# A change to a kernel

A Trainium2 kernel in raw Bass. Each change is traced through the code before it is run; then its result is given, and at the end why.

## The inputs

From the reference program:

~~~python
kernel_name = 'mk_xattn_ffn_d4_seqx_r8_913e8e'
~~~

The reference program's inputs, by name, type and shape:

~~~text
x: float32 [8, 256, 128]
ctx_1024: float32 [8, 64, 128]
L0_xattn_Wq: float32 [128, 128]
L0_xattn_Wkv: float32 [128, 16]
L0_xattn_Wo: float32 [128, 128]
L0_ffn_norm_g: float32 [128]
L0_ffn_norm_b: float32 [128]
L0_ffn_slot_g: float32 [128]
L0_ffn_slot_b: float32 [128]
L0_ffn_scale: float32 [1]
L0_ffn_slot_embeds: float32 [16, 64, 128]
L0_ffn_Wg: float32 [16, 128, 256]
L0_ffn_bg: float32 [16, 256]
L0_ffn_Wu: float32 [16, 128, 256]
L0_ffn_bu: float32 [16, 256]
L0_ffn_Wd: float32 [16, 256, 128]
L0_ffn_bd: float32 [16, 128]
L1_xattn_w_sim: float32 [384]
L1_xattn_b_sim: float32 [1]
L1_xattn_W_qv: float32 [512, 128]
L1_xattn_b_qv: float32 [128]
L1_ffn_gate_w: float32 [64, 128]
L1_ffn_gate_bias: float32 [64]
L1_ffn_Wg: float32 [64, 88, 128]
L1_ffn_Wu: float32 [64, 88, 128]
L1_ffn_Wd: float32 [64, 128, 88]
L1_ffn_Sg: float32 [176, 128]
L1_ffn_Su: float32 [176, 128]
L1_ffn_Sd: float32 [128, 176]
L2_xattn_Wq_w: float32 [128, 128]
L2_xattn_Wq_b: float32 [128]
L2_xattn_Wk_w: float32 [128, 128]
L2_xattn_Wk_b: float32 [128]
L2_xattn_Wv_w: float32 [128, 128]
L2_xattn_Wv_b: float32 [128]
L2_ffn_router_w: float32 [8, 128]
L2_ffn_w1: float32 [128, 1536]
L2_ffn_w2: float32 [1536, 128]
L3_xattn_Wk: float32 [128, 128]
L3_xattn_Wv: float32 [128, 128]
L3_xattn_bv: float32 [128]
L3_xattn_Wq: float32 [128, 128]
L3_xattn_bq: float32 [128]
L3_xattn_Wo: float32 [128, 128]
L3_xattn_bo: float32 [128]
L3_ffn_w1: float32 [512, 128]
L3_ffn_conv_w: float32 [512, 1, 3]
L3_ffn_conv_b: float32 [512]
L3_ffn_w2: float32 [128, 512]
~~~

## The kernel

This version passes the check below. Parts that the changes do not touch are left out, as marked.

~~~python
from contextlib import ExitStack
import concourse.bass as bass
from concourse import mybir
ALU = mybir.AluOpType
ACT = mybir.ActivationFunctionType
AX = mybir.AxisListType
F32 = mybir.dt.float32
BF16 = mybir.dt.bfloat16
F32R = mybir.dt.float32r
P = 128
B, N, D = 8, 256, 128
C = 64
T = B * N
NT = T // P
TB = N // P
# ... lines 16 to 40 left out
def build_program(nc, A, out):
    with ExitStack() as ctx:
        def sb(name, shape, dt=F32):
            return ctx.enter_context(nc.sbuf_tensor(name, shape, dt))
        def sem(name):
            return ctx.enter_context(nc.semaphore(name))
        psum = ctx.enter_context(nc.psum_tensor("psum", [P, 8, 512], F32))
        X = sb("X", [P, NT, D])
# ... lines 49 to 51 left out
        ident = sb("ident", [P, P])
# ... lines 53 to 56 left out
        scal = sb("scal", [P, 2])
        stats = sb("stats", [P, NT, 6])
        mv = sb("mv", [P, NT, 2])
        veps = sb("veps", [P, NT])
        rstd = sb("rstd", [P, NT])
# ... lines 62 to 68 stand in the diff
        wv0 = sb("wv0", [P, HD])
        wo0 = sb("wo0", [P, D])
        headmask = sb("headmask", [P, H0])
        seT = sb("seT", [P, ES])
        w1f = seT[:, 0:HID3]
# ... lines 74 to 96 left out
        xpad = xw[:, 0:2 * B * (N + 2)].rearrange("p (h t) -> p h t", h=2)
# ... lines 98 to 103 left out
        def carve(*shape, dt=F32):
            n = 1
            for k in shape:
                n *= k
            words = n if dt == F32 else (n + 1) // 2
            v = arena[:, taken[0]:taken[0] + words]
            taken[0] += words
            assert taken[0] <= ARENA, taken[0]
            if dt != F32:
                v = v.bitcast(dt)
            if len(shape) == 2:
                v = v.rearrange("p (a b) -> p a b", a=shape[0])
            elif len(shape) == 3:
                v = v.rearrange("p (a b c) -> p a b c", a=shape[0], b=shape[1])
            elif len(shape) == 4:
                v = v.rearrange("p (a b c d) -> p a b c d", a=shape[0], b=shape[1], c=shape[2])
            return v
        def bank(k):
            return psum[:, k, :]
# ... lines 123 to 143 left out
        taken[0] = eo_from
        eo = carve(NC0, B, D + 1)
        nmA = carve(NT)
        rinvA = carve(NT)
# ... lines 148 to 155 stand in the diff
        recB = carve(4, 2)
        taken[0] = at_experts
        eoT = carve(B, 2, S0)
        gel = carve(2, 512)
# ... lines 160 to 163 left out
        simT = carve(B // 2, N)
# ... lines 165 to 171 left out
        aT = carve(B // 2, N)
# ... lines 173 to 175 left out
        bt = carve(N)
        btn = carve(N)
# ... lines 178 to 297 left out
        et_sb = sem("et_sb")
        av_ready = sem("av_ready")
        y_ready = sem("y_ready")
        yT_ready = sem("yT_ready")
# ... lines 302 to 315 stand in the diff
        slots_mm = sem("slots_mm")
        slots_sb = sem("slots_sb")
        eg_ready = sem("eg_ready")
        eu_ready = sem("eu_ready")
# ... lines 320 to 365 left out
        down_done = sem("down_done")
        o1_done = sem("o1_done")
        ffn_tp = sem("ffn_tp")
        qk2_mm = sem("qk2_mm")
# ... lines 370 to 376 stand in the diff
        c3_mm = sem("c3_mm")
        c3_sb = sem("c3_sb")
        o2_sb = sem("o2_sb")
        wsum_done = sem("wsum_done")
# ... lines 381 to 400 left out
        def wide(ap, *shape):
            return ap.broadcast_to([P, *shape])
# ... lines 403 to 415 left out
        def logit_part(b, c0, n):
            return PT[:, c0:c0 + n, N * b:N * b + N]
# ... lines 418 to 423 left out
        def w2part(c, part):
            return w2all[:, c, P * part:P * part + P]
# ... lines 426 to 429 left out
        def padded(half, g):
            return xpad[:, half, :].rearrange("p (b n) -> p b n", b=B)[:, 2 * g:2 * g + 2, 1:N + 1]
# ... lines 432 to 434 left out
        def _(sp):
            xt = A["x"].rearrange("(t p) d -> p t d", p=P)
            for g in range(NG):
                sp.dma_start(X[:, 4 * g:4 * g + 4, :], xt[:, 4 * g:4 * g + 4, :]).then_inc(x_in[g], 16)
# ... lines 439 to 490 left out
            for g in range(NG):
                sp.wait_ge(x_done, 7 * NT + 4 * g + 4)
                sp.dma_start(ot[:, 4 * g:4 * g + 4, :], X[:, 4 * g:4 * g + 4, :]).then_inc(out_done, 16)
            sp.wait_ge(out_done, 16 * NG)
        @block.gpsimd
        def _(pool):
            step = [0]
            def then(ins):
                step[0] += 1
                ins.then_inc(pool_step, 1)
# ... lines 501 to 507 stand in the diff
                                    pattern=[[-1, P]], channel_multiplier=1))
            pool.memset(headmask[:, :], 1.0)
            then(pool.memset(ltmask[:, :, :], 1.0))
            then(pool.affine_select(out=headmask[:, :], in_=headmask[:, :], compare_op=ALU.is_ge, fill=0.0, base=0,
# ... lines 512 to 519 left out
            pool.tensor_copy(identb[:, :], ident[:, :]).then_inc(consts, 1)
            def ln_power(L, g):
                s = slice(4 * g, 4 * g + 4)
                pool.wait_ge(ln_var, NG * L + g + 1)
                if L != 1:
                    pool.tensor_tensor(rstd[:, s], veps[:, s], neghalf[:, s], ALU.pow).then_inc(ln_rstd, 1)
                    if applied_behind(L, g):
# ... lines 527 to 529 left out
                        then(pool.tensor_tensor(xn[:, s, :], X[:, s, :], wide(mv[:, s, 0:1], 4, D), ALU.subtract))
                        pool.tensor_tensor(xn[:, s, :], xn[:, s, :], wide(rstd[:, s].unsqueeze(2), 4, D), ALU.mult).then_inc(ln_xn, 1)
# ... lines 532 to 535 left out
                then(pool.tensor_tensor(rstd[:, s], rstd[:, s], epst[:, s], ALU.add))
# ... lines 537 to 601 left out
            def quantised_norm():
                def scaled(g):
                    s = slice(4 * g, 4 * g + 4)
                    pool.wait_ge(qi_done, 2 * g + 1)
                    pool.tensor_tensor(qa[:, s, :], xn[:, s, :], wide(qs3[:, s].unsqueeze(2), 4, D), ALU.mult).then_inc(ln_rstd, 1)
                for g in range(NG):
# ... lines 608 to 610 left out
                    then(pool.tensor_tensor(xn[:, s, :], X[:, s, :], wide(mv[:, s, 0:1], 4, D), ALU.subtract))
                    if g == 1:
                        scaled(0)
                    pool.tensor_tensor(xn[:, s, :], xn[:, s, :], wide(rstd[:, s].unsqueeze(2), 4, D), ALU.mult).then_inc(ln_xn, 1)
# ... lines 615 to 617 left out
            for L in range(LAYERS):
                if L == 7:
# ... lines 620 to 622 left out
                    pool.memset(edges[:, :, :, N + 1:N + 2].bitcast(F32), 0.0)
# ... lines 624 to 628 left out
                if L == 0:
                    pool.wait_ge(krep_done, 1)
                    for b in range(1, B, 2):
                        pool.tensor_tensor(kbd[:, b], wide(krep[:, b * C:(b + 1) * C].unsqueeze(1), H0, C),
                                           wide(headmask[:, :].unsqueeze(2), H0, C), ALU.mult).then_inc(kbd_done[1], 1)
                    pool.wait_ge(se_var, 1)
                    pool.tensor_tensor(srstd[:, 1, :], srstd[:, 0, :], neghalf[:, 0:ES // P], ALU.pow).then_inc(se_rstd, 1)
                if L == 1:
                    def shifted(n):
                        b, j = n // 4, n % 4
                        pool.wait_ge(row_sb, b + 1)
                        part = logit_part(b, 2 * j, 2)
                        pool.tensor_tensor(part, part, wide(row[:, :].unsqueeze(1), 2, N), ALU.subtract).then_inc(pt_shifted, 1)
                    for k in range(4 * B):
                        pool.wait_ge(brec_done, k + 1)
                        pool.tensor_tensor(qb[:, k % 4], qb[:, k % 4], wide(recB[:, k % 4].unsqueeze(2), 2, N), ALU.mult)\
# ... lines 645 to 652 left out
                if L == 2:
                    pool.wait_ge(ln_xn, NG * L + NG)
                    pool.tensor_tensor(X[:, :, :], X[:, :, :], wide(rows[:, ROW["qv1_b"], :].unsqueeze(1), NT, D), ALU.add)\
# ... lines 656 to 665 left out
                if L == 4:
# ... lines 667 to 669 left out
                    for part in range(3):
                        last = pool.affine_select(out=per_expert, in_=per_expert, compare_op=ALU.not_equal, fill=1.0, base=-E2 * part,
                                                  pattern=[[-1, E2], [0, P // 4]], channel_multiplier=1)
                        if part < 2:
# ... lines 674 to 678 left out
                if L == 6:
                    pool.wait_ge(ln_xn, NG * L + NG)
                    pool.tensor_tensor(X[:, :, :], X[:, :, :], wide(rows[:, ROW["o3_b"], :].unsqueeze(1), NT, D), ALU.add)\
# ... lines 682 to 686 left out
        def _(act):
            def copy(dst, src):
                return act.activation(dst, src, ACT.Copy)
            def load_table(func):
                act.activation(unused[:, :], epst[:, 0:1], func)
            def ln_evac_group(L, g):
                act.wait_ge(ln_tp, NG * L + g + 1)
                dst = xnT[:, 512 * g:512 * g + 512]
                if L == 1:
                    ins = act.activation(dst, bank(6 + g % 2), ACT.Identity, scale=cols[:, COL["norm_g"]:COL["norm_g"] + 1],
                                         bias=cols[:, COL["norm_b"]:COL["norm_b"] + 1])
                else:
                    ins = copy(dst, bank(6 + g % 2))
# ... lines 700 to 704 left out
            copy(krep, bank(0)).then_inc(krep_done, 1)
            act.wait_ge(consts, 1)
            vps = psum[:, 1, 0:B * HD].rearrange("p (b d) -> p b d", b=B)
            copy(vaug[0:C, :, 0, 0:HD], vps[0:C])
            copy(vaug[C:P, :, 1, 0:HD], vps[C:P]).then_inc(vaug_done, 1)
            ln_evac(0)
            for g in range(NG):
                act.wait_ge(q_mm, g + 1)
                act.activation(qT[:, 512 * g:512 * g + 512], bank(2 + g), ACT.Copy, scale=float(HD) ** -0.5).then_inc(q_sb, 1)
            for t in range(NT + 3):
                if t >= 3:
# ... lines 716 to 719 left out
                    copy(y0T[:, u % 2, :], psum[:, 7, 256:384]).then_inc(yT_sb, 1)
                if 1 <= t <= NT:
# ... lines 722 to 725 left out
                    copy(simET[:, u % 2, :], psum[:, 4:6, :].rearrange("p a n -> p (a n)")).then_inc(et_sb, 1)
                if t < NT:
# ... lines 728 to 730 left out
                    act.activation(simE[:, t % 2, :], simS[:, t % 2].rearrange("p h k -> p (h k)"), ACT.Exp).then_inc(exp_done, 1)
                if t == NT:
                    act.wait_ge(se_n, 2)
                    for g in range(2):
                        act.wait_ge(se_tp, g + 1)
                        act.activation(seT[:, 512 * g:512 * g + 512], bank(g), ACT.Identity, scale=slot_gs[:, 0:1], bias=slot_gs[:, 1:2])\
                            .then_inc(se_T, 1)
# ... lines 738 to 771 stand in the diff
                if q >= 8 and q % 4 == 0:
                    combine_exp(q // 4 - 2, 1)
                if q % 4 == 3 and q < 4 * B:
                    row_evac(q // 4)
# ... lines 776 to 779 left out
            def gate_up0_high(n, i, k, f):
# ... lines 781 to 783 left out
                copy(wgu_pair(f, 0), egu_part(k, f)).then_inc(wgu_hi, 1)
# ... lines 785 to 796 left out
            def eo_low(c):
                act.wait_ge(eoT_tp[0], c + 1)
                copy(eo[:, bass.ds(c, 1), 0:4, 0:D].rearrange("p a b o -> p (a b) o"), bank(6).rearrange("p (b o) -> p b o", o=D)).then_inc(eo_tok[0], 1)
# ... lines 800 to 824 left out
            load_table(ACT.Exp)
# ... lines 826 to 829 left out
            for q in range(B // 2):
# ... lines 831 to 833 left out
                for r in range(2):
                    own = slice(C * r, C * r + C)
                    last = act.activation(simT[own, q, :], psum[own, q, N * r:N * r + N], ACT.Identity, bias=dw2T[own, q:q + 1])
                last.then_inc(simT_sb, 1)
            for hf in range(2):
                act.wait_ge(sim_sub, hf + 1)
                act.activation(e1[:, 8 * hf:8 * hf + 8, :], s1[:, 8 * hf:8 * hf + 8, :], ACT.Exp).then_inc(sim_exp, 1)
            act.wait_ge(bt_max, 1)
            act.activation(bt[0:B, :], psum[0:B, 7, 0:N], ACT.Exp, bias=bsm[0:B, 0:1], accum_out=bsm[0:B, 1:2]).then_inc(bt_exp, 1)
            for hf in range(2):
                act.wait_ge(aT_tp, hf + 1)
                copy(aT[:, 2 * hf:2 * hf + 2, :], bank(2 + hf).rearrange("p (q n) -> p q n", q=2)).then_inc(aT_sb, 1)
            act.wait_ge(bt_tp, 2)
            copy(btT.rearrange("p (b w) -> p b w", b=B)[:, :, 0:2 * B:B],
                 psum[:, 7, 256:256 + TB * B].rearrange("p (k b) -> p b k", k=TB)).then_inc(btT_sb, 1)
            for g in range(NG):
                if g == 2:
                    act.wait_ge(hc_mm, 1)
                    copy(hc[0:B, :], psum[0:B, 7, 288:288 + D]).then_inc(hc_sb, 1)
                    act.wait_ge(hc_mm, 2)
                    copy(hcT, psum[:, 7, 416:416 + B]).then_inc(hc_sb, 1)
                act.wait_ge(hq_mm, g + 1)
                copy(hq_part(hqT, g), bank(HQ_BANKS[g]).rearrange("p (q n) -> p q n", q=2)).then_inc(hq_sb, 1)
            load_table(ACT.Sigmoid)
            for g in range(NG):
                r = slice(512 * g, 512 * g + 512)
                act.wait_ge(ln_tp, NG * 3 + g + 1)
                copy(xnT[:, r], bank(LN_BANKS[3][g])).then_inc(ln_xnT, 1)
                copy(norm_half(g, 0), bank(LN_BANKS[3][g])).then_inc(xh_hi, 1)
# ... lines 863 to 866 left out
            def gate_up1_high(c, slot, loaded):
# ... lines 868 to 870 left out
                copy(wgu[:, slot, 0, :], w1gu(slot)).then_inc(wgu_hi, 1)
            def down1_high(c, slot, loaded):
# ... lines 873 to 875 left out
                copy(wdn[:, slot, 0, :], w1dn(slot)).then_inc(wdn_hi, 1)
# ... lines 877 to 881 left out
            def hidden1_high(n, s):
# ... lines 883 to 885 left out
                copy(hh[:, s % 4, 0, :], h1[:, s % 2, :]).then_inc(hh_hi, 1)
# ... lines 887 to 889 left out
            copy(selr[:, :, :], sel1)
            for m in range(2 * NG):
                act.wait_ge(sg_ready, m + 1)
                act.activation(silS[0:I1, m, :], psum[0:I1, 3 + m % 2, :], ACT.Silu)
                copy(uS[0:I1, m, :], psum[0:I1, 5 + m % 2, :]).then_inc(sil_s, 1)
            silu1(0, 0)
            silu1(1, 1)
            for q in range(NG):
                act.wait_ge(rw_tp, q + 1)
                copy(rwr[:, 512 * q:512 * q + 512], bank(4 + q)).then_inc(rwr_hi, 1)
            for k in range(2 * RG):
                act.wait_ge(rb_mm, 2 * k + 1)
                copy(rwb[:, k // 2, 1024 * (k % 2):1024 * (k % 2) + 512], bank(4 + 2 * (k % 2))).then_inc(rb_sb[0], 1)
# ... lines 903 to 919 left out
            for q in range(NG):
# ... lines 921 to 924 left out
                copy(oT[:, 512 * q:512 * q + 512], bank(4 + q)).then_inc(o1_done, 1)
            def attention_tail(L, base):
                act.wait_ge(sim_sub, base + 3)
                for hf in range(2):
                    act.wait_ge(sim_sub, base + hf + 3)
                    act.activation(e2[:, 8 * hf:8 * hf + 8, :], s2[:, 8 * hf:8 * hf + 8, :], ACT.Exp).then_inc(sim_exp, 1)
                for g in range(NG):
                    act.wait_ge(e2_tp, 2 * base + g + 1)
                    copy(e2T[0:C, 512 * g:512 * g + 512], psum[0:C, 2 + g, :]).then_inc(e2_sb, 1)
            load_table(ACT.Exp)
# ... lines 935 to 938 left out
            for g in range(NG):
                r = slice(512 * g, 512 * g + 512)
                act.wait_ge(ln_tp, NG * 5 + g + 1)
                copy(xnT[:, r], bank(LN_BANKS[5][g])).then_inc(ln_xnT, 1)
                copy(norm_half(g, 0), bank(LN_BANKS[5][g])).then_inc(xh_hi, 1)
# ... lines 944 to 946 left out
            def up2_high(c):
                if c >= 2:
                    act.wait_ge(up_ready, DONE1 + NG * c - NG)
                copy(wgu[:, c % 2, 0, 0:P], w2part(c, 0)).then_inc(wgu_hi, 1)
            def down2_high(c):
                if c >= 2:
                    act.wait_ge(down_done, DONE1 + NG * c - NG)
                copy(wdn[:, c % 2, 0, :], w2part(c, 1)).then_inc(wdn_hi, 1)
            def hidden2_high(n):
# ... lines 956 to 958 left out
                copy(hh[:, n % 4, 0, :], h2[:, n % 2, :]).then_inc(hh_hi, 1)
# ... lines 960 to 963 left out
            for q in range(2):
                act.wait_ge(rw_tp, NG + q + 1)
                copy(cT[0:3 * E2, 1024 * q:1024 * q + 1024], bank(4 + q).bitcast(BF16)[0:3 * E2, :]).then_inc(rw_sb, 1)
            for k in range(4):
                act.wait_ge(rb_mm, NG * RG + 2 * k + 1)
                copy(cB[:, k // 2, 1024 * (k % 2):1024 * (k % 2) + 512], bank(4 + 2 * (k % 2))).then_inc(rb_sb[0], 1)
# ... lines 970 to 977 left out
            for q in range(NG):
                act.wait_ge(down_done, DONE1 + UNITS2 - NG + q + 1)
                copy(o2T[:, 512 * q:512 * q + 512], bank(4 + q)).then_inc(o2_sb, 1)
            act.wait_ge(w3_made, 1)
            for k in range(3):
                copy(hh[:, k, 0, :], w3f[:, k, :]).then_inc(w3_hi, 1)
            copy(cbias, convB[0:C, 3, :]).then_inc(w3_hi, 1)
            load_table(ACT.Exp)
# ... lines 986 to 988 left out
            for g in range(NG):
                act.wait_ge(c3_mm, g + 1)
                copy(c3T[:, 512 * g:512 * g + 512], bank((0, 1, 2, 3)[g])).then_inc(c3_sb, 1)
            load_table(ACT.Silu)
            def token_scale(g):
                act.wait_ge(qi_done, 2 * g + 2)
                for t in range(4 * g, 4 * g + 4):
                    last = act.activation(qa[:, t, :], qa[:, t, :], ACT.Copy, scale=rs3[:, t:t + 1])
                last.then_inc(xq_done, 1)
            def token_high(g):
                act.wait_ge(xq_tp, g + 1)
                copy(padded(0, g), bank(2 + g % 2).rearrange("p (b n) -> p b n", b=2)).then_inc(xq_hi, 1)
# ... lines 1001 to 1006 left out
            def scaled_pair(q):
# ... lines 1008 to 1010 left out
                for k in range(2):
                    last = act.activation(ga[:, q % 2, k, :], gt[:, q % 2, k, :], ACT.Copy, scale=qs4[:, 2 * q + k:2 * q + k + 1])
                last.then_inc(ga_done, 1)
            def integers_in(q):
# ... lines 1015 to 1017 left out
                copy(giT[:, q % 2].rearrange("p c n -> p (c n)"), bank(6).bitcast(BF16)).then_inc(gi_sb, 1)
# ... lines 1019 to 1035 left out
        def _(dve):
            step = [0]
            def then(ins):
                step[0] += 1
                ins.then_inc(dve_step, 1)
                dve.wait_ge(dve_step, step[0])
            def ln_stats(L, g):
# ... lines 1043 to 1047 left out
                for t in ts:
                    last = dve.bn_stats(stats[:, t, :], X[:, t, :])
# ... lines 1050 to 1054 left out
                dve.tensor_scalar(veps[:, s], mv[:, s, 1], EPS, None, ALU.add).then_inc(ln_var, 1)
            def ln_apply(L, g):
# ... lines 1057 to 1059 left out
                for t in range(4 * g, 4 * g + 4):
                    last = dve.tensor_scalar(xn[:, t, :], X[:, t, :], mv[:, t, 0:1], rstd[:, t:t + 1], ALU.subtract, ALU.mult)
# ... lines 1062 to 1085 left out
            def output_groups(L, base):
                for g in range(NG):
                    r = slice(4 * g, 4 * g + 4)
                    dve.wait_ge(ffn_tp, base + g + 1)
                    dve.tensor_tensor(X[:, r, :], bank(g).rearrange("p (t d) -> p t d", t=4), X[:, r, :], ALU.add).then_inc(x_done, 4)
# ... lines 1091 to 1094 left out
            def token_scales(g):
                r = slice(4 * g, 4 * g + 4)
                dve.wait_ge(ln_xn, NG * 7 + g + 1)
                then(dve.tensor_reduce(am3[:, r], xn[:, r, :], AX.X, ALU.max, apply_absolute_value=True))
# ... lines 1099 to 1102 left out
            def token_integers(g):
                r = slice(4 * g, 4 * g + 4)
                dve.wait_ge(ln_rstd, NG * 7 + g + 1)
                then(dve.tensor_scalar(qa[:, r, :], qa[:, r, :], MAGIC, MAGIC + 127.0, ALU.add, ALU.min))
# ... lines 1107 to 1118 left out
            for b in range(0, B, 2):
                dve.tensor_tensor(kbd[:, b], wide(krep[:, b * C:(b + 1) * C].unsqueeze(1), H0, C),
                                  wide(headmask[:, :].unsqueeze(2), H0, C), ALU.mult).then_inc(kbd_done[0], 1)
# ... lines 1122 to 1128 left out
            dve.tensor_scalar(srstd[:, 0, :], smv[:, :, 1], EPS, None, ALU.add).then_inc(se_var, 1)
# ... lines 1130 to 1134 left out
            for t in range(NT + 3):
                if t < NT:
                    dve.wait_ge(sim_ready, t + 1)
                    sim = psum[:, 2 * (t % 2):2 * (t % 2) + 2, :].rearrange("p a (h k) -> p (a h) k", k=C)
                    then(dve.tensor_reduce(mx0[:, t % 2, :], sim, AX.X, ALU.max))
                    if t >= 2:
                        dve.wait_ge(exp_done, t - 1)
                    dve.tensor_tensor(simS[:, t % 2], sim, wide(mx0[:, t % 2, :].unsqueeze(2), H0, C), ALU.subtract).then_inc(sim_used, 1)
                if t >= 3:
                    u = t - 3
                    dve.wait_ge(out_ready, u + 1)
                    dve.tensor_tensor(X[:, u, :], X[:, u, :], psum[:, 7, 0:D], ALU.add).then_inc(x_done, 1)
                    norm_behind(1, u)
                if 2 <= t <= NT + 1:
# ... lines 1149 to 1153 left out
                        dve.wait_ge(yT_ready, u - 1)
                    dve.tensor_tensor(y0[:, u % 2], av[:, :, 0:HD], wide(rden0[:, u % 2, :].unsqueeze(2), H0, HD), ALU.mult)\
                        .then_inc(y_ready, 1)
            def bmax(k):
# ... lines 1158 to 1187 stand in the diff
                if b >= 1:
                    dve.wait_ge(slots_mm, 2 * b - 1 + j // 2)
                dve.tensor_copy(qt[:, :, N * j:N * j + N], bank(4 + j % 2).rearrange("p (a n) -> p a n", a=TB)).then_inc(qt_sb, 1)
            bmax(0)
# ... lines 1192 to 1198 stand in the diff
                    brec(q + 1)
                qt_evac(q // 4, q % 4)
# ... lines 1201 to 1207 stand in the diff
                if later(e, 2):
                    dve.wait_ge(eu_ready, e * 2 - 2)
                slots_e = slotsT[:, bass.ds(e, 1), :, :].rearrange("p a b s -> p (a b s)")
                r = slice(512 * k, 512 * k + 512)
# ... lines 1212 to 1214 left out
            def hidden0(n, e, f):
# ... lines 1216 to 1219 left out
                dve.scalar_tensor_tensor(h0[:, f, :], bank(2 + f), ebias[:, bass.ds(e, 1), 2 + f:3 + f].rearrange("p a b -> p (a b)"),
                                         gel[:, f, :], ALU.add, ALU.mult).then_inc(h0_done, 1)
# ... lines 1222 to 1243 left out
            for t in range(NT):
                dve.wait_ge(comb_ready, t + 1)
                then(dve.reciprocal(rinvA[:, t:t + 1], psum[:, 2 + t % 4, D:D + 1]))
                dve.scalar_tensor_tensor(X[:, t, :], psum[:, 2 + t % 4, 0:D], rinvA[:, t:t + 1], X[:, t, :], ALU.mult, ALU.add)\
# ... lines 1248 to 1251 left out
            dve.tensor_scalar(cw, ctxT[:, :], cols[:, COL["w_sim3"]:COL["w_sim3"] + 1], cols[:, COL["w_sim1"]:COL["w_sim1"] + 1],
                              ALU.mult, ALU.add).then_inc(cw_done, 1)
            for hf in range(2):
# ... lines 1255 to 1257 left out
                then(dve.tensor_reduce(mx1[:, r], sim, AX.X, ALU.max))
                dve.tensor_copy(mx1b.rearrange("p (a q r) -> p q a r", a=TB, q=B // 2)[:, 2 * hf:2 * hf + 2],
                                mx1[:, r].rearrange("p (q a r) -> p q a r", q=2, a=TB))
                dve.tensor_tensor(s1[:, r, :], sim, wide(mx1[:, r].unsqueeze(2), 8, C), ALU.subtract).then_inc(sim_sub, 1)
            for hf in range(2):
                r = slice(8 * hf, 8 * hf + 8)
                dve.wait_ge(sim_exp, hf + 1)
                then(dve.tensor_reduce(den1[:, r], e1[:, r, :], AX.X, ALU.add))
                then(dve.reciprocal(rden1[:, r], den1[:, r]))
                dve.tensor_tensor(e1n[:, r, :], e1[:, r, :], wide(rden1[:, r].unsqueeze(2), 8, C), ALU.mult).then_inc(e1_norm, 1)
                if hf == 0:
                    dve.wait_ge(bt_tp, 1)
                    dve.tensor_reduce(bsm[0:B, 0:1], psum[0:B, 7, 0:N], AX.X, ALU.max, negate=True).then_inc(bt_max, 1)
# ... lines 1271 to 1273 left out
            for g in range(NG):
                dve.wait_ge(hq_sb, g + 1)
                dve.tensor_tensor(hq_part(xhT, g), hq_part(hqT, g), hq_part(xnT, g), ALU.mult).then_inc(xh_done, 1)
                if g == 1:
                    dve.wait_ge(hc_sb, 2)
                    for b in range(B):
                        last = dve.tensor_scalar(xcT[:, N * b:N * b + N], xnT[:, N * b:N * b + N], hcT[:, b:b + 1], None, ALU.mult)
# ... lines 1281 to 1283 left out
            for t in range(NT):
                dve.wait_ge(qv_ready, t + 1)
                dve.tensor_tensor(X[:, t, :], psum[:, 3 + t % 3, 0:D], X[:, t, :], ALU.add).then_inc(x_done, 1)
                norm_behind(3, t)
            def routing():
                dve.wait_ge(rl_sig, 2)
                then(dve.tensor_tensor(sfc, sc1, wide(gbias[:, :].unsqueeze(1), NT, E1), ALU.add))
# ... lines 1291 to 1304 left out
                then(dve.tensor_tensor(gs.rearrange("p t g -> p (t g)"), hi[:, :, at], lo[:, :, at], ALU.add))
# ... lines 1306 to 1308 left out
                then(dve.memset(topg[:, :, 4:8], 3.0e38))
                for t in range(NT):
                    last = dve.match_replace(gkeep[:, t, :], topg[:, t, :], gs[:, t, :], -3.0e38)
                then(last)
                then(dve.tensor_tensor(gkeep, gs, gkeep, ALU.not_equal))
                then(dve.tensor_tensor(t1.rearrange("p t (g j) -> p t g j", j=8), sfc.rearrange("p t (g j) -> p t g j", j=8),
                                       wide(gkeep.unsqueeze(3), NT, 8, 8), ALU.mult))
# ... lines 1316 to 1318 left out
                for t in range(NT):
                    last = dve.match_replace(t2[:, t, :], top8[:, t, :], t1[:, t, :], -3.0e38)
# ... lines 1321 to 1323 left out
                then(dve.tensor_reduce(rsum1[:, 0, :], t3, AX.X, ALU.add))
                then(dve.tensor_scalar(rsum1[:, 0, :], rsum1[:, 0, :], 1e-20, None, ALU.add))
                then(dve.reciprocal(rsum1[:, 1, :], rsum1[:, 0, :]))
                then(dve.tensor_scalar(rsum1[:, 1, :], rsum1[:, 1, :], 2.5, None, ALU.mult))
                for k in range(2):
                    last = dve.tensor_tensor(rw[:, :, k, :], t3, wide(rsum1[:, 1, :].unsqueeze(2), NT, E1), ALU.mult)
# ... lines 1330 to 1364 left out
            def project(L, base, qb_, kb_, vrow, mm):
# ... lines 1366 to 1368 left out
                else:
                    dve.tensor_scalar(k2T, bank(0), cols[:, kb_:kb_ + 1], None, ALU.add).then_inc(qk2_sb, 1)
                if L == 4:
                    weight_scales()
                for g in range(NG):
                    dve.wait_ge(qk2_mm, mm + g + 2)
                    dve.tensor_scalar(q2T[:, 512 * g:512 * g + 512], bank(2 + g), cols[:, qb_:qb_ + 1], float(D) ** -0.5, ALU.add, ALU.mult)\
                        .then_inc(qk2_sb, 1)
                dve.wait_ge(v2_mm, mm // 5 + 1)
                dve.tensor_tensor(v2[0:C], psum[0:C, 6:8, :].rearrange("p a (b d) -> p (a b) d", d=D),
                                  rows[0:C, vrow, :].unsqueeze(1).broadcast_to([C, B, D]), ALU.add).then_inc(v2_sb, 1)
            def softmax(base):
                for hf in range(2):
# ... lines 1382 to 1384 left out
                    then(dve.tensor_reduce(mx2[:, r], sim, AX.X, ALU.max))
                    dve.tensor_tensor(s2[:, r, :], sim, wide(mx2[:, r].unsqueeze(2), 8, C), ALU.subtract).then_inc(sim_sub, 1)
                for hf in range(2):
                    r = slice(8 * hf, 8 * hf + 8)
                    dve.wait_ge(sim_exp, base + hf + 3)
                    then(dve.tensor_reduce(den2[:, r], e2[:, r, :], AX.X, ALU.add))
                    then(dve.reciprocal(rden2[:, r], den2[:, r]))
            both = (w1f[:, :], w2f[:, :, :].rearrange("p c o -> p (c o)"))
            def weight_sums():
                for k in range(2):
                    last = dve.tensor_reduce(wsum[:, k:k + 1], both[k], AX.X, ALU.add, apply_absolute_value=True)
# ... lines 1396 to 1400 left out
            def integer_weights():
                for k in range(2):
                    last = dve.tensor_scalar(wa[:, k, :], both[k], wr[:, k:k + 1], MAGIC, ALU.mult, ALU.add)
# ... lines 1404 to 1413 left out
            for t in range(NT):
                dve.wait_ge(av2_ready, t + 1)
                dve.scalar_tensor_tensor(X[:, t, :], psum[:, t % 4, 0:D], rden2[:, t:t + 1], X[:, t, :], ALU.mult, ALU.add)\
# ... lines 1417 to 1424 left out
            dve.tensor_tensor(rs2[:, 0, :], best2[:, :, 0], best2[:, :, 1], ALU.add)
            then(dve.memset(best2[:, :, 2:8], 3.0e38))
            dve.tensor_scalar(rs2[:, 0, :], rs2[:, 0, :], 1e-20, None, ALU.add)
            for t in range(NT):
                last = dve.match_replace(rest2[:, t, :], best2[:, t, :], pr2[:, t, :], -3.0e38)
# ... lines 1430 to 1433 left out
            then(dve.tensor_tensor(cw2, cw2, wide(rs2[:, 1, :].unsqueeze(2), NT, E2), ALU.mult))
# ... lines 1435 to 1474 left out
            for t in range(NT):
                dve.wait_ge(av2_ready, NT + t + 1)
                dve.scalar_tensor_tensor(X[:, t, :], psum[:, 4 + t % 4, 0:D], rden2[:, t:t + 1], X[:, t, :], ALU.mult, ALU.add)\
                    .then_inc(x_done, 1)
                norm_behind(7, t)
            def quant_scale(q):
                r = slice(2 * q, 2 * q + 2)
                dve.wait_ge(g3_done, 2 * q + 2)
                then(dve.tensor_reduce(am4[:, r], gt[:, q % 2], AX.X, ALU.max, apply_absolute_value=True))
# ... lines 1484 to 1487 left out
            def integers(q):
                dve.wait_ge(ga_done, q + 1)
                then(dve.tensor_scalar(ga[:, q % 2], ga[:, q % 2], MAGIC, MAGIC + 127.0, ALU.add, ALU.min))
# ... lines 1491 to 1494 left out
            def outputs3(q):
                dve.wait_ge(l2_ready, q + 1)
                for k in range(2):
                    t = 2 * q + k
                    dve.scalar_tensor_tensor(X[:, t, :], psum[:, 7, P * k:P * k + P], rs4[:, t:t + 1], X[:, t, :], ALU.mult, ALU.add)\
# ... lines 1500 to 1514 left out
        def _(pe):
# ... lines 1516 to 1521 left out
            def ln_transpose(L, g):
# ... lines 1523 to 1531 left out
                for j in range(4):
                    last = pe.transpose(psum[:, into, P * j:P * j + P], xn[:, 4 * g + j, :], ident[:, :])
# ... lines 1534 to 1548 left out
            for t in range(NT + 3):
                if t < NT:
                    b = t // TB
# ... lines 1552 to 1559 left out
                if t == NT:
                    pe.wait_ge(se_n, 2)
                    pe.wait_ge(sim_used, NT - 1)
                    for g in range(2):
                        for j in range(4):
                            last = pe.transpose(psum[:, g, P * j:P * j + P], slot_n[:, 4 * g + j, :], ident[:, :])
                        last.then_inc(se_tp, 1)
                if t >= 3:
# ... lines 1568 to 1571 left out
                    pe.transpose(psum[:, 7, 256:384], y0[:, u % 2].rearrange("p h k -> p (h k)"), ident[:, :]).then_inc(yT_ready, 1)
                if 1 <= t <= NT:
# ... lines 1574 to 1576 left out
                    for j in range(H0 // 2):
                        last = pe.transpose(psum[:, 4 + j // 4, P * (j % 4):P * (j % 4) + P], simE[:, u % 2, P * j:P * j + P], ident[:, :])
# ... lines 1579 to 1585 left out
                if 2 <= t <= NT + 1:
                    u = t - 2
                    b = u // TB
# ... lines 1589 to 1595 left out
                    last.then_inc(av_ready, 1)
            for g in range(NG - 1):
                ln_transpose(1, g)
            pe.wait_ge(x_done, NT)
            def logits_slots(k):
# ... lines 1601 to 1607 stand in the diff
                last.then_inc(bl_ready, 1)
            def dispatch_T(k):
                b, j = k // 4, k % 4
                pe.wait_ge(bnorm_done, k + 1)
                if k >= 2:
                    pe.wait_ge(qt_sb, k - 1)
                for a in range(TB):
# ... lines 1615 to 1635 stand in the diff
                    if b:
                        pe.wait_ge(slots_sb, 2 * (b - 1) + hf + 1)
                    else:
                        pe.wait_ge(ln_xnT, 2 * NG)
                last = mm(bank(6 + hf), xn[:, 2 * b + a, :], qt[:, a, 512 * hf:512 * hf + 512], a == 0, a == TB - 1)
                if a == TB - 1:
# ... lines 1642 to 1645 left out
            logits_slots(1)
            logits_slots(2)
            for q in range(4 * B + 2):
                if q < 4 * B:
                    dispatch_T(q)
# ... lines 1651 to 1657 stand in the diff
                    shift_row(q // 4)
            pe.wait_ge(slots_sb, 2 * B)
            def gate_up0(n, k, f):
                slots_e = slice(512 * k, 512 * k + 512)
# ... lines 1662 to 1675 left out
            def outputs_T(c):
                pe.wait_ge(eo_sb, c * 2 + 2)
                for hf in range(2):
                    if later(c, 1):
                        pe.wait_ge(eo_tok[hf], c)
                    for j in range(4):
                        last = pe.transpose(psum[:, 6 + hf, P * j:P * j + P], eoT[:, 4 * hf + j].rearrange("p e s -> p (e s)"), ident[:, :])
# ... lines 1683 to 1702 left out
            pe.wait_ge(pt_sb, 2 * B)
            for t in range(NT):
                b = t // TB
# ... lines 1706 to 1716 left out
            def sim_T(q):
                pe.wait_ge(simT_sb, q + 2)
                for a in range(TB):
                    last = pe.transpose(psum[:, 4 + q // 2, 256 * (q % 2) + P * a:256 * (q % 2) + P * a + P],
                                        simT[:, q, P * a:P * a + P], ident[:, :])
# ... lines 1722 to 1737 left out
            for a in range(TB):
                last = pe.transpose(psum[0:B, 7, P * a:P * a + P], mx1b[:, B * a:B * a + B], ident[:, :])
            last.then_inc(bt_tp, 1)
            for u in range(NT // 2):
                pe.wait_ge(e1_norm, u // 4 + 1)
                last = pe.transpose(psum[:, 2 + u // 4, P * (u % 4):P * (u % 4) + P],
                                    e1n[:, 2 * u:2 * u + 2, :].rearrange("p r j -> p (r j)"), ident[:, :])
# ... lines 1745 to 1747 left out
            for a in range(TB):
                last = pe.transpose(psum[:, 7, 256 + B * a:256 + B * a + B], btn[0:B, P * a:P * a + P], ident[0:B, 0:B])
            last.then_inc(bt_tp, 1)
            def attended(b):
# ... lines 1752 to 1754 left out
                last = mm(psum[:, HQ_BANKS[2 * (q // 2) + r], N * (q % 2):N * (q % 2) + N], ctx_tok[own, q, :], aT[own, q, :])
# ... lines 1756 to 1764 left out
            for b in range(B // 2, B):
                if b == B - 2:
                    pe.wait_ge(hc_sb, 1)
                    pe.transpose(psum[:, 7, 416:416 + B], hc[0:B, :], ident[0:B, 0:B]).then_inc(hc_mm, 1)
# ... lines 1769 to 1808 left out
            def routing_rows():
                pe.wait_ge(rw_done, 1)
                for q in range(NG):
                    for j in range(4):
                        last = pe.transpose(psum[:, 4 + q, P * j:P * j + P], rw[:, 4 * q + j].rearrange("p k e -> p (k e)"), ident[:, :])
# ... lines 1814 to 1852 left out
            for g in range(NG):
                pe.wait_ge(o1_done, g + 1)
                for j in range(4):
                    last = pe.transpose(psum[:, g, P * j:P * j + P], oT[:, 512 * g + P * j:512 * g + P * j + P], ident[:, :])
# ... lines 1857 to 1865 left out
            def scores(base):
                for t in range(NT):
                    b = t // TB
# ... lines 1869 to 1873 left out
                for t in range(NT):
                    pe.wait_ge(sim_exp, base + t // 8 + 3)
                    last = pe.transpose(psum[0:C, 2 + t // 4, P * (t % 4):P * (t % 4) + P], e2[:, t, :], ident[:, :])
# ... lines 1877 to 1884 left out
            for t in range(NT):
                b = t // TB
# ... lines 1887 to 1945 left out
            for g in range(NG):
                pe.wait_ge(o2_sb, g + 1)
                for j in range(4):
                    last = pe.transpose(psum[:, g, P * j:P * j + P], o2T[:, 512 * g + P * j:512 * g + P * j + P], ident[:, :])
# ... lines 1950 to 1955 left out
            for b in range(B):
# ... lines 1957 to 1960 left out
                last = mm(psum[:, (0, 1, 2, 3)[g], N * (b % 2):N * (b % 2) + N], v2[0:C, b, :], e2T[0:C, N * b:N * b + N])
# ... lines 1962 to 1968 left out
            def tokens_T(g):
# ... lines 1970 to 1972 left out
                for j in range(4):
                    last = pe.transpose(psum[:, 2 + g % 2, P * j:P * j + P], qa[:, 4 * g + j, :], ident[:, :])
                last.then_inc(xq_tp, 1)
            def first3(t):
                g, at = t // 4, (N + 2) * (t // 2) + P * (t % 2)
# ... lines 1978 to 2021 left out
def kernel(**inputs):
# ... lines 2023 to 2092 left out
    return r.results[0]["out"].reshape(B, N, D)
~~~

## The check

Each version is built for the chip and then run in the instruction-level simulator with its race detector on. The run must end, and the outputs must be finite and agree with the reference within bounds. A version can fail by a data race, a semaphore race, a deadlock, NaN or inf, wrong values, a read of memory that it has not written, or a refusal by the build. The simulator fills memory that was never written with NaN and refuses most reads of bytes that still belong to an earlier tile.

## Change 1, to the kernel above

~~~diff
--- before.py
+++ after.py
@@ -62,7 +62,6 @@
         rtmp = sb("rtmp", [P, NT])
         neghalf = sb("neghalf", [P, NT])
         unused = sb("unused", [P, 1])
-        zero = sb("zero", [P, 1])
         epst = sb("epst", [P, NT])
         wq0 = sb("wq0", [P, D])
         wk0 = sb("wk0", [P, D])
@@ -148,8 +147,8 @@
         at_experts = taken[0]
         qb = carve(4, 2, N)
         qt = carve(TB, ES)
-        least = carve(2, N)
-        least1 = carve(N)
+        most = carve(2, N)
+        most1 = carve(N)
         row = carve(N)
         nmB = carve(4, 2)
         sumB = carve(4, 2)
@@ -302,14 +301,15 @@
         yT_sb = sem("yT_sb")
         out_ready = sem("out_ready")
         bl_ready = sem("bl_ready")
+        logits_sb = sem("logits_sb")
         bmax_done = sem("bmax_done")
         bexp_done = sem("bexp_done")
         brec_done = sem("brec_done")
         bnorm_done = sem("bnorm_done")
         bT_ready = sem("bT_ready")
         qt_sb = sem("qt_sb")
-        least_done = sem("least_done")
-        least_mm = sem("least_mm")
+        most_done = sem("most_done")
+        most_mm = sem("most_mm")
         row_sb = sem("row_sb")
         pt_shifted = sem("pt_shifted")
         pt_sb = sem("pt_sb")
@@ -370,7 +370,6 @@
         qk2_sb = sem("qk2_sb")
         v2_mm = sem("v2_mm")
         v2_sb = sem("v2_sb")
-        rden2_done = sem("rden2_done")
         e2_tp = sem("e2_tp")
         e2_sb = sem("e2_sb")
         av2_ready = sem("av2_ready")
@@ -501,7 +500,6 @@
                 pool.wait_ge(pool_step, step[0])
             pool.memset(neghalf[:, :], -0.5)
             pool.memset(epst[:, :], EPS)
-            pool.memset(zero[:, :], 0.0)
             pool.memset(ones[:, :], 1.0)
             then(pool.memset(ident[:, :], 0.0))
             then(pool.affine_select(out=ident[:, :], in_=ident[:, :], compare_op=ALU.not_equal, fill=1.0, base=0,
@@ -738,34 +736,40 @@
             for g in range(NG - 1):
                 ln_evac_group(1, g)
             act.wait_ge(x_done, NT)
+            def logits_evac(k):
+                act.wait_ge(bmax_done, k + 1)
+                copy(logit_part(k // 4, 2 * (k % 4), 2), bank(k % 3).rearrange("p (c n) -> p c n", c=2)).then_inc(logits_sb, 1)
             def bexp(k):
                 act.wait_ge(bmax_done, k + 1)
                 if k >= 4:
                     act.wait_ge(bT_ready, k - 3)
                 for c in range(2):
-                    last = act.activation(qb[:, k % 4, c, :], logit_part(k // 4, 2 * (k % 4) + c, 1).rearrange("p a n -> p (a n)"), ACT.Exp, scale=-1.0,
+                    last = act.activation(qb[:, k % 4, c, :], psum[:, k % 3, N * c:N * c + N], ACT.Exp,
                                           bias=nmB[:, k % 4, c:c + 1], accum_out=sumB[:, k % 4, c:c + 1])
                 last.then_inc(bexp_done, 1)
             def row_evac(b):
-                act.wait_ge(least_mm, 2 * b + 2)
+                act.wait_ge(most_mm, 2 * b + 2)
                 if b >= 1:
                     act.wait_ge(pt_shifted, 4 * b)
                 copy(row, psum[:, 3, N:2 * N]).then_inc(row_sb, 1)
             def combine_exp(b, hf):
                 act.wait_ge(pt_shifted, 4 * b + 2 * hf + 2)
                 part = logit_part(b, 4 * hf, 4)
-                act.activation(part, part, ACT.Exp, scale=-1.0).then_inc(pt_sb, 1)
+                act.activation(part, part, ACT.Exp).then_inc(pt_sb, 1)
             def slots_evac(b, hf):
                 act.wait_ge(slots_mm, 2 * b + hf + 1)
                 act.activation(slotsT[:, 8 * hf:8 * hf + 8, b, :], bank(6 + hf).rearrange("p (e s) -> p e s", s=S0), ACT.Identity,
                                scale=cols[:, COL["norm_g"]:COL["norm_g"] + 1], bias=cols[:, COL["norm_b"]:COL["norm_b"] + 1])\
                     .then_inc(slots_sb, 1)
+            logits_evac(0)
             bexp(0)
             ln_evac_group(1, NG - 1)
-            bexp(1)
-            bexp(2)
+            for k in (1, 2):
+                logits_evac(k)
+                bexp(k)
             for q in range(4 * B + 5):
                 if q + 3 < 4 * B:
+                    logits_evac(q + 3)
                     bexp(q + 3)
                 if q >= 6 and q % 4 == 2:
                     combine_exp(q // 4 - 1, 0)
@@ -1158,30 +1162,26 @@
                 dve.wait_ge(bl_ready, k + 1)
                 if k >= 4:
                     dve.wait_ge(bexp_done, k - 3)
-                for c in range(2):
-                    last = dve.tensor_tensor_reduce(
-                        out=logit_part(k // 4, 2 * (k % 4) + c, 1).rearrange("p a n -> p (a n)"), in0=psum[:, k % 3, N * c:N * c + N],
-                        in1=wide(zero[:, :], N), scale=-1.0, scalar=3.0e38, op0=ALU.add, op1=ALU.min,
-                        accum_out=nmB[:, k % 4, c:c + 1])
-                last.then_inc(bmax_done, 1)
+                dve.tensor_reduce(nmB[:, k % 4, :], bank(k % 3).rearrange("p (c n) -> p c n", c=2), AX.X, ALU.max, negate=True)\
+                    .then_inc(bmax_done, 1)
             def brec(k):
                 dve.wait_ge(bexp_done, k + 1)
                 if k >= 4:
                     dve.wait_ge(bnorm_done, k - 3)
                 dve.reciprocal(recB[:, k % 4, :], sumB[:, k % 4, :]).then_inc(brec_done, 1)
             def shift(b):
-                dve.wait_ge(least_mm, 2 * b + 1)
-                dve.tensor_reduce(nmA[:, TB * b:TB * b + TB], psum[:, 3, 0:N].rearrange("p (a n) -> p a n", a=TB), AX.X, ALU.min)\
-                    .then_inc(least_done, 1)
-            def least_logits(k):
+                dve.wait_ge(most_mm, 2 * b + 1)
+                dve.tensor_reduce(nmA[:, TB * b:TB * b + TB], psum[:, 3, 0:N].rearrange("p (a n) -> p a n", a=TB), AX.X, ALU.max)\
+                    .then_inc(most_done, 1)
+            def most_logits(k):
                 b, j = k // 4, k % 4
                 if j:
-                    dve.wait_ge(bmax_done, k + 1)
-                    then(dve.tensor_tensor(least, logit_part(b, 0, 2) if j == 1 else least, logit_part(b, 2 * j, 2), ALU.min))
+                    dve.wait_ge(logits_sb, k + 1)
+                    then(dve.tensor_tensor(most, logit_part(b, 0, 2) if j == 1 else most, logit_part(b, 2 * j, 2), ALU.max))
                 if j == 3:
                     if b >= 1:
-                        dve.wait_ge(least_mm, 2 * b)
-                    dve.tensor_tensor(least1, least[:, 0, :], least[:, 1, :], ALU.min).then_inc(least_done, 1)
+                        dve.wait_ge(most_mm, 2 * b)
+                    dve.tensor_tensor(most1, most[:, 0, :], most[:, 1, :], ALU.max).then_inc(most_done, 1)
             def qt_evac(b, j):
                 k = 4 * b + j
                 dve.wait_ge(bT_ready, k + 1)
@@ -1192,7 +1192,7 @@
             ln_apply(1, NG - 1)
             bmax(1)
             bmax(2)
-            least_logits(1)
+            most_logits(1)
             brec(0)
             for q in range(4 * B):
                 if q + 1 < 4 * B:
@@ -1201,7 +1201,7 @@
                 if q + 3 < 4 * B:
                     bmax(q + 3)
                 if q + 2 < 4 * B:
-                    least_logits(q + 2)
+                    most_logits(q + 2)
                 if q % 4 == 3:
                     shift(q // 4)
             def slot_halves(e, k):
@@ -1601,7 +1601,7 @@
                 b, j = k // 4, k % 4
                 pe.wait_ge(ln_xnT, NG + b // 2 + 1)
                 if k >= 3:
-                    pe.wait_ge(bmax_done, k - 2)
+                    pe.wait_ge(bexp_done, k - 2)
                 for c in range(2):
                     ch = 2 * j + c
                     last = mm(psum[:, k % 3, N * c:N * c + N], seT[:, P * ch:P * ch + P], xnT[:, N * b:N * b + N])
@@ -1615,21 +1615,21 @@
                     for c in range(2):
                         last = pe.transpose(psum[:, 4 + j % 2, N * a + P * c:N * a + P * c + P], qb[:, k % 4, c, P * a:P * a + P], ident[:, :])
                 last.then_inc(bT_ready, 1)
-            def least_T(b):
-                pe.wait_ge(least_done, 2 * b + 1)
+            def most_T(b):
+                pe.wait_ge(most_done, 2 * b + 1)
                 if b >= 1:
-                    pe.wait_ge(least_done, 2 * b)
+                    pe.wait_ge(most_done, 2 * b)
                 for a in range(TB):
-                    last = pe.transpose(psum[:, 3, P * a:P * a + P], least1[:, P * a:P * a + P], ident[:, :])
-                last.then_inc(least_mm, 1)
+                    last = pe.transpose(psum[:, 3, P * a:P * a + P], most1[:, P * a:P * a + P], ident[:, :])
+                last.then_inc(most_mm, 1)
             def shift_row(b):
-                pe.wait_ge(least_done, 2 * b + 2)
+                pe.wait_ge(most_done, 2 * b + 2)
                 if b >= 1:
                     pe.wait_ge(row_sb, b)
                 for a in range(TB):
                     t = TB * b + a
                     last = mm(psum[:, 3, N + P * a:N + P * a + P], nmA[:, t:t + 1].broadcast_to([P, P]), ident[:, :])
-                last.then_inc(least_mm, 1)
+                last.then_inc(most_mm, 1)
             def slots_part(b, hf, a):
                 if a == 0:
                     pe.wait_ge(qt_sb, 4 * b + 2 * hf + 2)
@@ -1651,7 +1651,7 @@
                     if q + 3 < 4 * B:
                         logits_slots(q + 3)
                 if q % 4 == 2:
-                    least_T(q // 4)
+                    most_T(q // 4)
                 if q >= 2:
                     slots_part((q - 2) // 4, (q - 2) % 4 // 2, q % 2)
                 if q % 4 == 3:
~~~

### Trace

1. The hunks in order.
 - SBUF tensor `zero` is removed.
 - `least`/`least1` become `most`/`most1` with the same shapes.
 - Semaphore `logits_sb` is added, `least_*` becomes `most_*`, and `rden2_done` is removed.
 - The Pool memset of `zero` is removed.
 - ACT gains `logits_evac`, copying bank k%3 into PT. `bexp` reads PSUM, `scale=-1.0` goes from both exps, and the issue order changes.
 - DVE: `bmax` becomes one max `tensor_reduce` with `negate=True`. `shift` and `most_logits` use max, and `most_logits` waits on `logits_sb`.
 - PE: `logits_slots` waits on `bexp_done`; the other edits there are renames.

2. Signs. The old PT held -logit, and nmB held min(-logit) = -max. The new `dve.tensor_reduce(nmB[:, k % 4, :], ..., AX.X, ALU.max, negate=True)` must also leave -max. The untouched `bsm` line uses the same form, and its result is the bias of an Exp. `bexp` becomes exp(logit - max), as before. For the combine, PT holds logit and nmA the max over slots (most over chunks, transpose, reduce max). `row` carries that max, Pool subtracts it, and Exp without scale gives exp(logit - max). The old form was exp(-(-logit - min(-logit))), the same value. The exponents stay at or below 0, so nothing overflows.

3. Shapes and legality. `bank(k % 3)` is 512 fp32, viewed as [P, 2, 256]. The reduce over X gives [P, 2], the shape of `nmB[:, k % 4, :]`. `logit_part(k // 4, 2 * (k % 4), 2)` is [P, 2, 256], matching the copy's source. For k=31 it covers b=7, chunks 6 and 7, in bounds. VectorE and ScalarE may read PSUM, and each new instruction has one PSUM input. Both destinations are SBUF.

4. Could PE overwrite a bank that ACT still reads? Both `logits_evac(k)` and `bexp(k)` read bank k%3. `logits_slots(k)` for k>=3 has `pe.wait_ge(bexp_done, k - 2)`. For k=3 that is bexp_done 1, hence bexp(0), the last reader of bank 0. For k=17 it is 15, hence bexp(14), bank 2. For k=31 it is 29, hence bexp(28), bank 1. The increment sits on the second activation. The copy and first activation precede it on ScalarE, whose queue the Trainium skill's TensorE page calls strict FIFO. The passing code leans on the same completion order for the pair of `vaug` copies under one `vaug_done`. The kept wait would have been fatal had it remained on `bmax_done`; it was changed, so this closes.

5. Can DVE and ACT meet in a bank? DVE reads bank k%3 only in `bmax(k)`, and ACT starts after `act.wait_ge(bmax_done, k + 1)`. `bmax(k+3)` needs bl_ready k+4, which follows bexp(k) through step 4. Meanwhile bmax(k+1) and bmax(k+2) use the other two banks. No same-bank pair is left unordered.

6. Who writes PT before each read? `most_logits(1)` reads chunks 0..3 of b=0 after logits_sb 2, so the copies for k=0 and 1 have landed. A middle one, k=14 (b=3, j=2), waits 15; the last, k=31, waits 32, and ACT issues 32 copies in all: 0, then 1 and 2, then q+3 for q=0..28. Pool's `shifted` waits row_sb b+1. `row_evac(b)` sits at ACT q=4b+3, after logits_evac(4b+3) at q=4b. DVE's reads of the unshifted PT finish before most_done, most_mm, row_sb in turn, so Pool cannot overwrite them early.

7. PT formerly had DVE as first writer; could ACT now write too early over older arena data? `logits_evac(k)` waits bmax_done k+1, and `bmax(k)` follows every wait DVE previously passed before writing PT. ACT also keeps `act.wait_ge(x_done, NT)`. Its ordering contains the old one.

8. Reuse of nmB, sumB and qb. `bmax(k)` for k>=4 waits bexp_done k-3, so bexp(k-4) has read slot k%4. `bexp` retains bT_ready k-3 for qb, and that chain passes through brec, which read sumB. The `most1` guard `most_mm, 2 * b` remains.

9. Does the startup deadlock? `most_logits(1)` now stands before `brec(0)` and waits for logits_evac(1). ACT reaches it after bexp(0) and `ln_evac_group(1, NG - 1)`. That group needs the transposes of group 3; DVE issued `ln_apply(1, NG - 1)` earlier, and bmax(1) and bmax(2) ran before. The PE lines just before `logits_slots(1)` are left out, but DVE has already passed bl_ready 3, so PE is beyond them. Nothing there can need brec(0).

10. Does the loop deadlock? DVE at q runs brec(q+1), qt_evac(q), bmax(q+3), most_logits(q+2). The last waits logits_sb q+3, the first ACT action of trip q-1. The next trip's brec(q+2) already waited on bexp(q+2) in that same ACT trip; only `shift`, at q=4b+3, lies between. The ACT trip that must then be finished is 4b+1, which has neither row_evac nor combine_exp by its printed conditions. `slots_evac` placement is left out; slots_mm comes from earlier dispatches, and slots_part on PE at trip 4b+1 comes before shift_row(b) at 4b+3. For q=4b+5, row_evac(b) needs shift(b), issued at 4b+3. PE's new wait bexp_done q+1 in logits_slots(q+3) follows dispatch_T(q), whose bnorm_done q+1 already implies it. At the end, q=29..31 issue no more logits. No cycle appears.

11. Bank 3: could most_T(b+1) write while row_evac(b) reads? most_T(b+1) needs most_logits(4b+7), which needs logits_sb 4b+8, issued by ACT at q=4b+4 after row_evac(b) at 4b+3. That is ordered.

12. After the loop, the experts reuse these banks. `pe.wait_ge(slots_sb, 2 * B)` comes after dispatch_T(31), so bexp(31) is done. PE cannot meet a late ACT read.

13. Removed names. No printed line uses `zero` or `rden2_done` afterwards; left-out lines cannot be checked. The memset did not pass through `then`, so pool_step counts hold. One semaphore is added and one dropped, and SBUF shrinks.

14. Weighing. The riskiest new access is ACT's two-stage read of bank k%3 against PE's rewrite; `pe.wait_ge(bexp_done, k - 2)` closes it. The earlier wait on logits_sb is the next risk, closed by steps 9 and 10. A pass is expected, with residual risk in unseen lines.

Verdict before the run: it passes the check (chance of passing: 90 in 100).

### Result

The version passed the check. It also gave the right result on a Trainium2 chip.

## Why change 1 passed

A near version failed with a data race:

~~~text
PsumBankConflict: PSUM bank conflict (core 0): Activation READ(psum) and the earlier DVE READ(psum) both use PSUM bank 0, partitions 0-31, and nothing orders them: the earlier instruction is DVE instruction #211 and engine Activation is only synchronized with DVE instructions through #201.
Prior Instruction I-2936 : DVE TensorReduce wait:S[bl_ready]>=1 out=[dt.float32@arena_set+29792:[[29900, 128], [1, 2]]] in=[dt.float32@psum_set:[[4096, 128], [256, 2], [1, 256]]] op=AluOpType.max axis=AxisListType.X negate=True  update:S[bmax_done]++1
[cut]
~~~

From that version to this one:

~~~diff
--- before.py
+++ after.py
@@ -738,5 +738,5 @@
             act.wait_ge(x_done, NT)
             def logits_evac(k):
-                act.wait_ge(bl_ready, k + 1)
+                act.wait_ge(bmax_done, k + 1)
                 copy(logit_part(k // 4, 2 * (k % 4), 2), bank(k % 3).rearrange("p (c n) -> p c n", c=2)).then_inc(logits_sb, 1)
             def bexp(k):
~~~

The easiest place to break it was bank k%3, which DVE already read and ACT now reads as well. DVE reduces it in `bmax(k)`, and ACT copies it in `logits_evac(k)` and then exponentiates it in `bexp(k)`. The line that keeps DVE and ACT apart is `act.wait_ge(bmax_done, k + 1)` in `logits_evac`.

The near version had `act.wait_ge(bl_ready, k + 1)` there. `bmax(k)` waits on that same count, so both engines could start on one PE signal. The message names DVE's `TensorReduce` (`wait:S[bl_ready]>=1`, updating `bmax_done`) and an Activation read of bank 0, partitions 0-31. Activation was synchronized with DVE only through #201, not #211. The Activation instruction is cut off; it is likely the copy in `logits_evac(0)`, since `bexp` waits on `bmax_done`.

Both accesses are reads. The deciding rule is in the message and in the Trainium skill's PSUM page: two engines on one bank and quadrant collide, reads against reads included. By that page the overlap raises `PSUM_COLLISION` on the chip; the near version on a chip was not run.

The next round is closed too. `logits_slots(k + 3)` refills the bank only after `bexp_done` k+1. `bmax(k + 3)` then waits for that fill's `bl_ready`.

The trace in hindsight. The forecast was right. Step 5 decided it: it quotes the exact wait that the near version lacked.

Step 4 is false in "The kept wait would have been fatal had it remained on `bmax_done`". PE runs `dispatch_T(q)` before `logits_slots(q+3)`, and that waits `bnorm_done` q+1. Pool multiplies only after `brec_done` q+1, and `brec(q)` waits `bexp_done` q+1, the same count as the new wait. Step 10 itself says the wait is implied. The line that increments `bnorm_done` is left out, and that variant was not run.

The other recounted numbers hold, including 32 ACT copies (k = 0, 1, 2, then 29). Steps 9, 10 and 13 rested partly on left-out lines. The pass settles their doubts about deadlock and removed names.

To carry over. When a second engine starts reading a PSUM bank, check that it waits on the first reader's completion and not on the producer's signal that both share, because two reads of one bank and quadrant also conflict.
